# A change to a kernel

A Trainium2 kernel in raw Bass. Each change is traced through the code before it is run; then its result is given, and at the end why.

## The inputs

From the reference program:

~~~python
kernel_name = 'mk_macaron_d1_jaxref_r8_b58ce0'
_drawn_inputs = setup_inputs
def setup_inputs(seed: int=0):
    np.random.seed(seed)
    _w = jnp.asarray
    def _L0_attn_setup():
        import jax, jax.numpy as jnp
        import numpy as np
        D_MODEL, N_HEADS, N_KV, HEAD_DIM, D_LAT = (128, 8, 2, 128, 32)
        N_REP = N_HEADS // N_KV
        B, T = (2, 256)
        key = jax.random.key(seed)
        ks = jax.random.split(key, 8)
        s = lambda fan_in: 1.0 / np.sqrt(fan_in)
        return {'x': jax.random.normal(ks[0], (B, T, D_MODEL), jnp.float32), 'wq': jax.random.normal(ks[1], (D_MODEL, N_HEADS * HEAD_DIM), jnp.float32) * s(D_MODEL), 'wk_down': jax.random.normal(ks[2], (D_MODEL, N_KV * D_LAT), jnp.float32) * s(D_MODEL), 'wv_down': jax.random.normal(ks[3], (D_MODEL, N_KV * D_LAT), jnp.float32) * s(D_MODEL), 'wk_up': jax.random.normal(ks[4], (D_LAT, HEAD_DIM), jnp.float32) * s(D_LAT), 'wv_up': jax.random.normal(ks[5], (D_LAT, HEAD_DIM), jnp.float32) * s(D_LAT), 'wo': jax.random.normal(ks[6], (N_HEADS * HEAD_DIM, D_MODEL), jnp.float32) * s(N_HEADS * HEAD_DIM)}
    _L0_attn_in = _L0_attn_setup()
    def _L0_ffn_setup():
        import jax, jax.numpy as jnp
        import numpy as np
        TOP_K = 2
        EPS = 1e-10
        key = jax.random.key(seed)
        k1, k2, k3, k4 = jax.random.split(key, 4)
        B, S, H, E = (4, 256, 128, 8)
        tokens = jax.random.normal(k1, (B, S, H), dtype=jnp.float32)
        router_w = jax.random.normal(k2, (E, H), dtype=jnp.float32) * (1.0 / np.sqrt(H))
        router_b = jax.random.normal(k3, (E,), dtype=jnp.float32) * 0.01
        expert_weights = jax.random.normal(k4, (E, H, H), dtype=jnp.float32) * (1.0 / np.sqrt(H))
        return {'tokens': tokens, 'router_w': router_w, 'router_b': router_b, 'expert_weights': expert_weights}
    _L0_ffn_in = _L0_ffn_setup()
    _d = {'L0_attn_x': _L0_attn_in['x'], 'L0_attn_wq': _L0_attn_in['wq'], 'L0_attn_wk_down': _L0_attn_in['wk_down'], 'L0_attn_wv_down': _L0_attn_in['wv_down'], 'L0_attn_wk_up': _L0_attn_in['wk_up'], 'L0_attn_wv_up': _L0_attn_in['wv_up'], 'L0_attn_wo': _L0_attn_in['wo'], 'L0_ffn_router_w': _L0_ffn_in['router_w'], 'L0_ffn_router_b': _L0_ffn_in['router_b'], 'L0_ffn_expert_weights': _L0_ffn_in['expert_weights']}
    _x0 = _d['L0_attn_x']
    _d['L0_attn_x'] = jax.random.normal(jax.random.fold_in(jax.random.key(seed), 1), (4, 1024, 128), dtype=_x0.dtype)
    del _x0
    return _d
def setup_inputs(seed=0):
    import zlib
    import numpy as np
    out = dict(_drawn_inputs(seed))
    spreads = {}
    factors = {}
    for name, (base, spread) in spreads.items():
        noise = np.random.default_rng([zlib.crc32(name.encode()), seed]).standard_normal(out[name].shape)
        drawn = base * np.exp(spread * noise) if base else spread * noise
        out[name] = jnp.asarray(drawn.astype(out[name].dtype))
    for name, factor in factors.items():
        out[name] = (out[name] * factor).astype(out[name].dtype)
    return out
~~~

## The kernel

This version passes the check below. Parts that the changes do not touch are left out, as marked.

~~~python
from contextlib import ExitStack
import concourse.bass as bass
from concourse import mybir
F32 = mybir.dt.float32
F32R = mybir.dt.float32r
BF16 = mybir.dt.bfloat16
FP16 = mybir.dt.float16
ALU = mybir.AluOpType
ACT = mybir.ActivationFunctionType
AX = mybir.AxisListType
NB, T, D = 4, 1024, 128
P = 128
NT = T // P
CH = 512
NC = T // CH
TC = CH // P
NE = 8
NH, NKV, DL = 8, 2, 32
NR = NH // NKV
NU = NH * NC
SCALE = float(D) ** -0.5
LN_EPS = 1e-5
EPS = 1e-10
# ... lines 24 to 61 stand in the diff
    h, c = divmod(u, NC)
    return h * NBL + (TC - 1 if c == 0 else NBL - 1)
UNIT_ENDS = {last_block(u): u for u in range(NU)}
# ... lines 65 to 72 stand in the diff
def job_slot(j):
    return j * 3 // 2
JOB_AT = {job_slot(j): j for j in range(JOBS)}
ENTRIES = []
for _m in range(NS):
    if _m % NBL == MAX_LEAD - NBL - ROW_LEAD:
        ENTRIES.append(("row", _m // NBL - 1))
# ... lines 80 to 87 stand in the diff
    return not isinstance(b, int) or 0 <= b < NB
def need(engine, semaphore, value):
    if not isinstance(value, int) or value > 0:
        engine.wait_ge(semaphore, value)
# ... lines 92 to 112 left out
def macaron(nc, x, wq, wk_down, wv_down, wk_up, wv_up, wo, router_w, router_b, experts, out):
    ctx = ExitStack()
    with ctx:
        def sb(name, shape, dt=F32):
            return ctx.enter_context(nc.sbuf_tensor(name, shape, dt))
        def sem(name):
            return ctx.enter_context(nc.semaphore(name))
        def sems(name, n):
            return [sem(f"{name}{i}") for i in range(n)]
        bank = [ctx.enter_context(nc.psum_tensor(f"bank{i}", [P, CH], F32)) for i in range(8)]
# ... lines 123 to 127 left out
        half_power = sb("half_power", [P, NT])
# ... lines 129 to 140 left out
        down_hi = sb("down_hi", [P, 2 * NKV * DL], F32R)
        down_lo = sb("down_lo", [P, 2 * NKV * DL], F32R)
        we_hi = sb("we_hi", [P, NE * D], F32R)
        we_lo = sb("we_lo", [P, NE * D], F32R)
        rw_hi = sb("rw_hi", [P, NE], F32R)
        rw_lo = sb("rw_lo", [P, NE], F32R)
        wo_lat = sb("wo_lat", [P, NKV, D])
        x0 = sb("x0", [P, NT, D])
        x1 = sb("x1", [P, NT, D])
# ... lines 150 to 164 stand in the diff
        g_k = sb("g_k", [P, NT, NE])
# ... lines 166 to 173 stand in the diff
        k_lo = sb("k_lo", [NKV * DL, T], F32R)
# ... lines 175 to 191 stand in the diff
        const_step = sem("const_step")
        set_up = sem("set_up")
        prep_pe = sem("prep_pe")
# ... lines 195 to 197 left out
        bn_done = sems("bn_done", 3)
        stat_step = sems("stat_step", 3)
        rstd_step = sems("rstd_step", 3)
        xn_ready = sems("xn_ready", 3)
        xT_psum = sems("xT_psum", 3)
        xhi_ready = sems("xhi_ready", 3)
        xlo_ready = sems("xlo_ready", 3)
        logits_done = sems("logits_done", 2)
# ... lines 206 to 212 stand in the diff
        k_done = sem("k_done")
        v_done = sem("v_done")
        qhi_ready = sem("qhi_ready")
        qlo_ready = sem("qlo_ready")
# ... lines 217 to 223 stand in the diff
        m_merged = sem("m_merged")
        mT_psum = sem("mT_psum")
        mT_ready = sem("mT_ready")
        mlo_ready = sem("mlo_ready")
# ... lines 228 to 234 stand in the diff
        yT_ready = sem("yT_ready")
        attn_done = sem("attn_done")
        x2_ready = sem("x2_ready")
# ... lines 238 to 247 stand in the diff
            sp.dma_start(wk_up_sb[:], wk_up).then_inc(w_loaded, N_DMA)
            sp.dma_start(wv_up_sb[:], wv_up).then_inc(w_loaded, N_DMA)
            sp.dma_start(rw_sb[:], router_w).then_inc(w_loaded, N_DMA)
# ... lines 251 to 272 left out
            def slot(k, s):
# ... lines 274 to 281 left out
                if real(b):
                    if ls == STACK_1:
# ... lines 284 to 304 stand in the diff
        @block.gpsimd
        def _(pool):
            steps = [0]
            def step(ins):
                ins.then_inc(const_step, 1)
                steps[0] += 1
                pool.wait_ge(const_step, steps[0])
# ... lines 312 to 322 left out
            select(mask_kq[:], 0, [[1, P]], -1, ALU.is_ge, MASKED)
# ... lines 324 to 332 stand in the diff
                    h = ls // NBL
# ... lines 334 to 355 stand in the diff
            def copy(dst, src):
                return nc.scalar.activation(dst, src, ACT.Copy)
            act.wait_ge(w_loaded, 9 * N_DMA)
# ... lines 359 to 363 left out
            for n in range(2):
                act.wait_ge(prep_pe, 2 + n)
                copy(wqT[:, cols(n)], bank[1 + n][:]).then_inc(prep_act, 1)
            act.wait_ge(prep_pe, 4)
# ... lines 368 to 398 stand in the diff
            def slot(k, s):
                b, ls = at(k, s + ROW_LEAD)
# ... lines 401 to 407 left out
                if real(b):
# ... lines 409 to 411 left out
                    nc.scalar.activation(prob[:, ls % NP, 0:w], bank[ST + ls % NST][:, 0:w], ACT.Exp,
                                         scale=SCALE).then_inc(p_ready, 1)
            def front(b, s):
# ... lines 415 to 420 stand in the diff
                        need(act, stacked[h], b * N_DMA * (6 if h % NR == 0 else 3))
                    for c in range(NC):
                        act.wait_ge(k_done, b * NC + c + 1)
                        copy(k_hi[:, cols(c)], bank[FB + c][0:NKV * DL, :]).then_inc(khi_ready, 1)
                if 1 <= s - PROJ <= NKV * NC:
                    n = s - PROJ - 1
                    g, c = divmod(n, NC)
                    act.wait_ge(q_done, b * NKV * NC + n + 1)
# ... lines 429 to 435 stand in the diff
                if 0 <= n < NKV * NC:
                    g, c = divmod(n, NC)
                    act.wait_ge(yT_psum, b * NKV * NC + n + 1)
                    copy(yT[:, g, cols(c)], bank[FB + n % NFB][:]).then_inc(yT_ready, 1)
            def back(b, s):
# ... lines 441 to 446 stand in the diff
            V = nc.vector
# ... lines 448 to 457 stand in the diff
            dve.wait_ge(prep_act, 1)
            low(we_lo[:], we_sb[:], we_hi[:]).then_inc(prep_dve, 1)
            dve.wait_ge(prep_act, 2)
            low(down_lo[:], down_sb[:], down_hi[:]).then_inc(prep_dve, 1)
            dve.wait_ge(prep_act, 4)
            low(rw_lo[:], bank[0][:, 2 * DL:2 * DL + NE], rw_hi[:]).then_inc(prep_dve, 1)
# ... lines 464 to 475 stand in the diff
                        if n == 0:
                            dve.wait_ge(bn_done[l], (b + 1) * NT)
# ... lines 478 to 495 stand in the diff
                if n == 2:
# ... lines 497 to 504 stand in the diff
            logits = bank[FB][:, 0:NT * NE].rearrange("p (t e) -> p t e", t=NT)
            def routing(b, f, lo, hi):
                def step(n, op, *args, **kw):
                    if lo <= n < hi:
                        if n == 0:
                            dve.wait_ge(logits_done[f], b + 1)
                        else:
                            dve.wait_ge(gate_step[f], b * GATE_STEPS + n)
                        if n == 13:
                            dve.wait_ge(gate_exp[f], b + 1)
                        op(*args, **kw).then_inc(gate_step[f], 1)
# ... lines 516 to 538 left out
                step(20, V.reciprocal, r[6], r[6])
# ... lines 540 to 595 stand in the diff
                    u = UNIT_ENDS[ls]
# ... lines 597 to 609 stand in the diff
                if real(b) and ls % NBL == NBL - 1:
                    h = ls // NBL
                    dve.wait_ge(mx_red, b * NS + ls + 1)
# ... lines 613 to 615 left out
                if real(b):
                    h, (i, kc) = ls // NBL, MBLOCKS[ls % NBL]
                    w = min(CH, (i + 1) * P - kc * CH)
# ... lines 619 to 632 stand in the diff
            def front(b, s):
                if s == FRONT:
                    dve.wait_ge(x_loaded, (b + 1) * N_DMA)
# ... lines 636 to 642 stand in the diff
                        dve.wait_ge(khi_ready, b * NC + c + 1)
                        low(k_lo[:, cols(c)], bank[FB + c][0:NKV * DL, :], k_hi[:, cols(c)]).then_inc(klo_ready, 1)
                if 2 <= s - PROJ <= NKV * NC + 1:
                    n = s - PROJ - 2
                    g, c = divmod(n, NC)
# ... lines 648 to 654 stand in the diff
                    dve.wait_ge(attn_done, b * NC + c + 1)
                    if c == 0:
                        dve.wait_ge(kept, (b + 1) * N_DMA)
# ... lines 658 to 660 left out
            def back(b, s):
                if s == BACK:
                    dve.wait_ge(x2_ready, (b + 1) * NC)
# ... lines 664 to 670 stand in the diff
            mm = nc.tensor.matmul
# ... lines 672 to 686 left out
            for h in range(NH):
                g, r = divmod(h, NR)
                last = mm(bank[4][r * DL:(r + 1) * DL, g * D:(g + 1) * D], upT[:, DL:2 * DL], wo_sb[:, h, :],
                          start=True, stop=True)
# ... lines 691 to 708 stand in the diff
                last.then_inc(xT_psum[l], 1)
            def three(dst, lhs, rhs):
                mm(dst, lhs[0], rhs[0], start=True, stop=False)
                mm(dst, lhs[0], rhs[1], start=False, stop=False)
# ... lines 713 to 733 stand in the diff
                what, i = ENTRIES[(n - 2) % len(ENTRIES)]
# ... lines 735 to 740 left out
            def maximum(b, ls):
# ... lines 742 to 749 left out
                if diagonal:
                    last = mm(into[:, w - P:w], ident_b[:], mask_qk[:], start=False, stop=True)
                last.then_inc(mx_done, 1)
# ... lines 753 to 785 stand in the diff
                b, ls = at(k, s + ROW_LEAD)
# ... lines 787 to 802 left out
                for back_by in range(PV_LAG + PV_HOLD, PV_LAG - 1, -1):
                    b, ls = at(k, s - back_by)
# ... lines 805 to 825 stand in the diff
                    if n in (1, 2):
                        pe.wait_ge(klo_ready, b * NC + n)
# ... lines 828 to 844 stand in the diff
                        pe.wait_ge(yT_ready, b * NKV * NC + 1)
                    for i in range(TC):
                        last = nc.tensor.transpose(bank[FB + n % NFB][:, i * P:(i + 1) * P],
# ... lines 848 to 850 left out
                if n == NKV * NC:
                    pe.wait_ge(yT_ready, (b + 1) * NKV * NC)
                    for c in range(NC):
                        for i in range(TC):
                            t = c * TC + i
                            for g in range(NKV):
                                last = mm(bank[FB + c + 1][:, i * D:(i + 1) * D], yT[:, g, t * P:(t + 1) * P],
                                          wo_lat[:, g, :], start=g == 0, stop=g == NKV - 1)
                        last.then_inc(attn_done, 1)
            def back(b, s):
# ... lines 861 to 868 stand in the diff
def kernel(**inputs):
# ... lines 870 to 882 left out
~~~

## The check

Each version is built for the chip and then run in the instruction-level simulator with its race detector on. The run must end, and the outputs must be finite and agree with the reference within bounds. A version can fail by a data race, a semaphore race, a deadlock, NaN or inf, wrong values, a read of memory that it has not written, or a refusal by the build. The simulator fills memory that was never written with NaN and refuses most reads of bytes that still belong to an earlier tile. The race detector takes semaphore waits and drains, with what follows from them, as order. Queue order serves between TensorE's matmuls and transposes, except in the row-tile case below; on another engine it does not order a compute instruction's write after an earlier compute instruction's read, whatever the distance. It also counts as data races, when nothing orders them, two engines on one PSUM bank and 32-partition quadrant, reads included; two matmuls from different row tiles of one tiling mode into one bank and quadrant; and two Pool instructions in which different Q7 cores both read or both write the same 16 partitions, the cores being counted from each operand's start partition. A wait on an engine's compute instruction covers its earlier compute instructions. Most reads of SBUF or PSUM bytes last written under another tensor's name are refused, padding included.

## Change 1, to the kernel above

~~~diff
--- before.py
+++ after.py
@@ -24,38 +24,39 @@
 MASKED = -1e30
 MROW = 3 * DL
 KROWS = MROW + 2
-VCOLS = 3 * DL + 1
+VCOLS = DL + 1
 BLOCKS = [(c, j) for c in range(NC) for j in range(TC * (c + 1))]
 MBLOCKS = [(i, k) for i in range(NT) for k in range(i // TC + 1)]
 NBL = len(BLOCKS)
 NS = NH * NBL
 GS = NS // NKV
-MAX_LEAD = 22
-ROW_LEAD = 7
-PV_LAG = 4
+MAX_LEAD = 20
+ROW_LEAD = 6
+PV_LAG = 3
 PV_HOLD = 2
 NORM_LAG = PV_LAG + 1
 NP = 8
 NST = 2
 MX, ST, OB, FB = 0, 2, 4, 5
 NFB = 3
-CUT = 5
+CUT = 4
 JOIN = 5
 KEEP = 12
-FRONT = 11
-BACK = 62
-STACK_1, VPARTS_1 = 3, 3 + PV_LAG
-POWER, XN, XT, XLO = 4, 5, 6, 7
-LOGITS, ROUTE, Y, PICK = 9, 10, 11, 3
+FRONT = 5
+BACK = 39
+STACK_1, VALUES_1 = 3, 3 + PV_LAG
+POWER, XN, XT, XLO = 4, 6, 9, 10
+XT_STEP = 2
+LOGITS, ROUTE, PICK = 14, 16, 3
 ROUTE_SLOTS = 4
-LN1 = FRONT + Y + 28
-PROJ = LN1 + 9
+Y = [18, 34]
+LN1 = FRONT + Y[0] + 25
+PROJ = LN1 + XT + XT_STEP + 3
 STACK_0 = PROJ + 7
+HALF = NE // 2
 STAT_STEPS = 7
 GATE_STEPS = 25
 N_DMA = 16
-TILE_STEPS = NE + 1
-COMB = NT * TILE_STEPS
 JOBS = 2 * NT
 CONST_STEPS = 9
 def last_block(u):
@@ -65,8 +66,9 @@
 def offset(s):
     c, j = BLOCKS[s % NBL]
     return max(0, j - TC * c) * P
-def on_pool(s):
-    return s % 24 != 23
+def diagonal(s):
+    c, j = BLOCKS[s % NBL]
+    return j >= TC * c
 def values_slot(s):
     n = BLOCKS[s % NBL][1]
     return s + max(0, PV_HOLD - n) + PV_LAG
@@ -80,8 +82,6 @@
     ENTRIES.append(("block", _m))
 ENTRY = {e: n for n, e in enumerate(ENTRIES)}
 assert len(ENTRIES) % 2 == 0
-def splits(s, pool):
-    return sum(on_pool(i) == pool for i in range(s + 1))
 def at(k, s):
     return k + s // NS if s // NS else k, s % NS
 def real(b):
@@ -150,15 +150,15 @@
         x1_kept = sb("x1_kept", [P, NT, D])
         x2 = sb("x2", [P, NT, D])
         x3 = sb("x3", [P, NT, D])
-        stats = sb("stats", [P, NT, 6])
-        neg_mean = sb("neg_mean", [P, NT])
-        diff = sb("diff", [P, NT])
-        var_eps = sb("var_eps", [P, NT])
-        rstd = sb("rstd", [P, NT])
-        shift = sb("shift", [P, NT])
+        stats = sb("stats", [P, 3, NT, 6])
+        neg_mean = sb("neg_mean", [P, 3, NT])
+        diff = sb("diff", [P, 3, NT])
+        var_eps = sb("var_eps", [P, 3, NT])
+        rstd = sb("rstd", [P, 3, NT])
+        shift = sb("shift", [P, 3, NT])
         xn = sb("xn", [P, NT, D])
-        xT_hi = sb("xT_hi", [P, T], F32R)
-        xT_lo = sb("xT_lo", [P, T], F32R)
+        xT_hi = sb("xT_hi", [P, 2, T], F32R)
+        xT_lo = sb("xT_lo", [P, 2, T], F32R)
         g_l = sb("g_l", [P, NT, NE])
         g_s = sb("g_s", [P, NT, NE])
         g_e = sb("g_e", [P, NT, NE])
@@ -166,8 +166,10 @@
         g_1 = sb("g_1", [P, NT, NE])
         g_2 = sb("g_2", [P, NT, NE])
         g_r = sb("g_r", [P, 8, NT])
-        gate = sb("gate", [P, NT, NE])
-        odd_sum = sb("odd_sum", [P, 2, D])
+        gate = sb("gate", [P, 2, NT, NE])
+        dve_sum = sb("dve_sum", [P, 2, 2, D])
+        scaled = sb("scaled", [P, 2, 2, 2, D])
+        pair_sum = sb("pair_sum", [P, 2, 2, D])
         q_hi = sb("q_hi", [P, NKV, T], F32R)
         q_lo = sb("q_lo", [P, NKV, T], F32R)
         k_hi = sb("k_hi", [NKV * DL, T], F32R)
@@ -175,17 +177,14 @@
         q_stack = sb("q_stack", [KROWS, NH, T], F32R)
         k_stack = sb("k_stack", [KROWS, NKV, T], F32R)
         v_lat = sb("v_lat", [P, NT, NKV, DL])
-        v_parts = sb("v_parts", [P, NT, NKV, VCOLS + 1], BF16)
-        v_rest = sb("v_rest", [P, NT, DL])
+        v_use = sb("v_use", [P, NT, NKV, VCOLS])
         m_part = sb("m_part", [P, NH, 2, NT])
         m_fin = sb("m_fin", [P, NH, NT])
         mT = sb("mT", [NT, NH, P])
         mT_hi = sb("mT_hi", [NT, NH, P], F32R)
         mT_lo = sb("mT_lo", [NT, NH, P], F32R)
         prob = sb("prob", [P, NP, CH])
-        prob_lo = sb("prob_lo", [P, NP, CH], FP16)
         rden = sb("rden", [P, 2, TC])
-        o_sum = sb("o_sum", [P, 2, TC, DL])
         y_lat = sb("y_lat", [P, NT, NH, DL])
         yT = sb("yT", [P, NKV, T])
         w_loaded = sem("w_loaded")
@@ -206,7 +205,10 @@
         gate_step = sems("gate_step", 2)
         gate_exp = sems("gate_exp", 2)
         y_done = sems("y_done", 2)
-        comb = sems("comb", 2)
+        dve_picked = sems("dve_picked", 2)
+        act_picked = sems("act_picked", 2)
+        pair_step = sems("pair_step", 2)
+        tile_done = sems("tile_done", 2)
         stored = sem("stored")
         kept = sem("kept")
         q_done = sem("q_done")
@@ -217,7 +219,7 @@
         khi_ready = sem("khi_ready")
         klo_ready = sem("klo_ready")
         v_ready = sem("v_ready")
-        v_step = sems("v_step", NKV)
+        v_placed = sems("v_placed", NKV)
         stacked = sems("stacked", NH)
         mx_done = sem("mx_done")
         mx_red = sem("mx_red")
@@ -228,7 +230,6 @@
         m_row = sems("m_row", 2)
         st_done = sem("st_done")
         p_ready = sem("p_ready")
-        split_done = {True: sem("split_pool"), False: sem("split_dve")}
         pv_done = sem("pv_done")
         norm_step = sem("norm_step")
         yT_psum = sem("yT_psum")
@@ -238,10 +239,12 @@
         CREDIT = 1
         def per_expert(ap):
             return ap.unsqueeze(2).to_broadcast([P, NT, NE])
-        def upper_half(s, w):
-            return prob[:, s % NP, :].bitcast(BF16)[:, 1:2 * w:2]
         def cols(c):
             return slice(c * CH, (c + 1) * CH)
+        def others_tiles(b, f):
+            if f == 0:
+                return (b - 2) * NT + CREDIT
+            return min(b + 3, NB) * NT if isinstance(b, int) else (b + 3) * NT
         block = ctx.enter_context(nc.Block())
         @block.sync
         def _(sp):
@@ -284,21 +287,23 @@
                         stack(b, 1)
                     if ls == KEEP:
                         need(sp, x2_ready, b * NC)
-                        sp.wait_ge(comb[0], (b + 1) * COMB)
+                        sp.wait_ge(tile_done[0], (b + 1) * NT)
                         sp.dma_start(x1_kept[:], x1[:]).then_inc(kept, N_DMA)
             def front(b, s):
                 if s == FRONT:
-                    need(sp, comb[0], b * COMB)
-                    sp.dma_start(x0[:], x[bass.ds(b, 1)].rearrange("o (t p) d -> p (o t) d", p=P))\
+                    tokens = x[bass.ds(b, 1)].rearrange("o (t p) d -> p (o t) d", p=P)
+                    need(sp, tile_done[0], b * NT)
+                    sp.dma_start(x0[:], tokens)\
                         .then_inc(x_loaded, N_DMA)
                 if s == STACK_0:
                     stack(b, 0)
             def join(b, s):
                 pass
             def back(b, s):
-                if s == BACK + Y + job_slot(JOBS - 1) + PICK + 2:
-                    sp.wait_ge(comb[1], (b + 1) * COMB + CREDIT)
-                    sp.dma_start(out[bass.ds(b, 1)].rearrange("o (t p) d -> p (o t) d", p=P), x3[:])\
+                if s == BACK + Y[1] + job_slot(JOBS - 1) + PICK + 1:
+                    tokens = out[bass.ds(b, 1)].rearrange("o (t p) d -> p (o t) d", p=P)
+                    sp.wait_ge(tile_done[1], (b + 1) * NT + CREDIT)
+                    sp.dma_start(tokens, x3[:])\
                         .then_inc(stored, N_DMA)
             timeline(sp, slot, front, join, back)
             sp.wait_ge(stored, NB * N_DMA + CREDIT)
@@ -324,9 +329,30 @@
             assert steps[0] == CONST_STEPS
             def norm_power(b, l):
                 pool.wait_ge(stat_step[l], (b + 1) * STAT_STEPS)
-                nc.gpsimd.tensor_tensor(rstd[:], var_eps[:], half_power[:], ALU.pow).then_inc(rstd_step[l], 1)
+                nc.gpsimd.tensor_tensor(rstd[:, l], var_eps[:, l], half_power[:], ALU.pow).then_inc(rstd_step[l], 1)
                 pool.wait_ge(rstd_step[l], b * 2 + 1)
-                nc.gpsimd.tensor_tensor(shift[:], neg_mean[:], rstd[:], ALU.mult).then_inc(rstd_step[l], 1)
+                nc.gpsimd.tensor_tensor(shift[:, l], neg_mean[:, l], rstd[:, l], ALU.mult).then_inc(rstd_step[l], 1)
+            def finish_tile(b, f, t, dst):
+                if t == 0:
+                    if f == 1:
+                        pool.wait_ge(stored, b * N_DMA + CREDIT)
+                    else:
+                        need(pool, kept, b * N_DMA)
+                both = pair_sum[:, t % 2]
+                step = b * 2 * NT + 2 * t
+                pool.wait_ge(act_picked[f], (b * NT + t + 1) * HALF)
+                nc.gpsimd.tensor_tensor(both, scaled[:, t % 2, 0], scaled[:, t % 2, 1], ALU.add)\
+                    .then_inc(pair_step[f], 1)
+                pool.wait_ge(dve_picked[f], (b * NT + t + 1) * HALF)
+                pool.wait_ge(pair_step[f], step + 1)
+                nc.gpsimd.tensor_tensor(both, both, dve_sum[:, t % 2], ALU.add).then_inc(pair_step[f], 1)
+                pool.wait_ge(pair_step[f], step + 2)
+                nc.gpsimd.tensor_tensor(dst[:, t, :], pair_sum[:, t % 2, 0], pair_sum[:, t % 2, 1], ALU.add)\
+                    .then_inc(tile_done[f], 1)
+            def expert_piece(b, f, n, dst):
+                j = JOB_AT.get(n - PICK)
+                if j is not None and j % 2:
+                    finish_tile(b, f, j // 2, dst)
             def slot(k, s):
                 b, ls = at(k, s + ROW_LEAD)
                 if ls % NBL == 0 and real(b):
@@ -334,22 +360,18 @@
                     pool.wait_ge(mT_ready, b * 2 * NH + 2 * h + 2)
                     nc.gpsimd.tensor_tensor(mT_lo[:, h, :], mT[:, h, :], mT_hi[:, h, :].bitcast(F32),
                                             ALU.subtract).then_inc(mlo_ready, 1)
-                b, ls = at(k, s)
-                if real(b) and on_pool(ls):
-                    w = CH - offset(ls)
-                    pool.wait_ge(p_ready, b * NS + ls + 1)
-                    nc.gpsimd.tensor_tensor(prob_lo[:, ls % NP, 0:w], prob[:, ls % NP, 0:w],
-                                            upper_half(ls, w), ALU.subtract).then_inc(split_done[True], 1)
             def front(b, s):
                 if s == FRONT + POWER:
                     norm_power(b, 0)
                 if s == LN1 + POWER:
                     norm_power(b, 1)
+                expert_piece(b, 0, s - FRONT - Y[0], x1)
             def join(b, s):
                 pass
             def back(b, s):
                 if s == BACK + POWER:
                     norm_power(b, 2)
+                expert_piece(b, 1, s - BACK - Y[1], x3)
             timeline(pool, slot, front, join, back)
         @block.scalar
         def _(act):
@@ -368,31 +390,52 @@
             copy(aq_hi[:], bank[3][:, 0:NH * DL]).then_inc(prep_act, 1)
             act.wait_ge(prep_pe, 5)
             copy(wo_lat[:].rearrange("p g n -> p (g n)"), bank[4][:, 0:NKV * D]).then_inc(prep_act, 1)
-            def normalise(b, l, src, c):
-                if c == 0:
+            def normalise(b, l, src, n):
+                if n == 0:
                     act.wait_ge(rstd_step[l], b * 2 + 2)
-                for t in range(c * TC, (c + 1) * TC):
-                    nc.scalar.activation(xn[:, t, :], src[:, t, :], ACT.Identity, bias=shift[:, t:t + 1],
-                                         scale=rstd[:, t:t + 1]).then_inc(xn_ready[l], 1)
+                    if l == 0:
+                        need(act, xT_psum[1], b * NC)
+                    elif l == 1:
+                        act.wait_ge(xT_psum[0], (b + 1) * NC)
+                        need(act, xT_psum[2], (b - 1) * NC)
+                    else:
+                        act.wait_ge(xT_psum[0], min(b + 3, NB) * NC if isinstance(b, int) else (b + 3) * NC)
+                        act.wait_ge(xT_psum[1], min(b + 2, NB) * NC if isinstance(b, int) else (b + 2) * NC)
+                for t in range(2 * n, 2 * n + 2):
+                    nc.scalar.activation(xn[:, t, :], src[:, t, :], ACT.Identity, bias=shift[:, l, t:t + 1],
+                                         scale=rstd[:, l, t:t + 1]).then_inc(xn_ready[l], 1)
             def high_part(b, l, c):
                 if c == 0:
                     if l == 0:
                         need(act, v_done, b)
-                        need(act, y_done[1], (b - 2) * JOBS + CREDIT)
                     elif l == 1:
                         act.wait_ge(y_done[0], (b + 1) * JOBS)
-                    elif isinstance(b, int):
-                        act.wait_ge(v_done, min(b + 3, NB))
+                    else:
                         act.wait_ge(y_done[1], b * JOBS + CREDIT)
-                    else:
-                        act.wait_ge(v_done, b + 3)
                 act.wait_ge(xT_psum[l], b * NC + c + 1)
-                copy(xT_hi[:, cols(c)], bank[FB + c][:]).then_inc(xhi_ready[l], 1)
+                copy(xT_hi[:, l // 2, cols(c)], bank[FB + c][:]).then_inc(xhi_ready[l], 1)
             def norm_piece(b, l, src, n):
-                if n in (XN, XN + 1):
+                if 0 <= n - XN < NT // 2:
                     normalise(b, l, src, n - XN)
-                if n in (XT, XT + 1):
-                    high_part(b, l, n - XT)
+                if n in (XT, XT + XT_STEP):
+                    high_part(b, l, (n - XT) // XT_STEP)
+            def expert_piece(b, f, n):
+                j = JOB_AT.get(n - PICK)
+                if j is None or j % 2 == 0:
+                    return
+                t = j // 2
+                if t == 0:
+                    act.wait_ge(gate_step[f], (b + 1) * GATE_STEPS)
+                    need(act, tile_done[1 - f], others_tiles(b, f))
+                if t < 2:
+                    need(act, tile_done[f], b * NT + f * CREDIT)
+                else:
+                    act.wait_ge(tile_done[f], b * NT + t - 1 + f * CREDIT)
+                act.wait_ge(y_done[f], b * JOBS + j + 1 + f * CREDIT)
+                for i in range(HALF):
+                    nc.scalar.activation(scaled[:, t % 2, i // 2, i % 2, :], bank[FB + j % NFB][:, i * D:(i + 1) * D],
+                                         ACT.Copy, scale=gate[:, f, t, HALF + i:HALF + i + 1])\
+                        .then_inc(act_picked[f], 1)
             def gate_exponent(b, f):
                 act.wait_ge(gate_step[f], b * GATE_STEPS + 3)
                 nc.scalar.activation(g_e[:], g_s[:], ACT.Exp).then_inc(gate_exp[f], 1)
@@ -415,6 +458,7 @@
                 norm_piece(b, 0, x0, s - FRONT)
                 if s == FRONT + ROUTE:
                     gate_exponent(b, 0)
+                expert_piece(b, 0, s - FRONT - Y[0])
                 norm_piece(b, 1, x1, s - LN1)
                 if s == PROJ:
                     for h in range(NH):
@@ -429,7 +473,7 @@
                     copy(q_hi[:, g, cols(c)], bank[FB + (n + 2) % NFB][:]).then_inc(qhi_ready, 1)
                 if s == PROJ + NKV * NC + 1:
                     act.wait_ge(v_done, b + 1)
-                    need(act, v_step[1], b * 4)
+                    need(act, v_placed[1], b)
                     copy(v_lat[:].rearrange("p t g l -> p (t g l)"), bank[FB][:]).then_inc(v_ready, 1)
             def join(b, s):
                 n = s - JOIN
@@ -441,6 +485,7 @@
                 norm_piece(b, 2, x2, s - BACK)
                 if s == BACK + ROUTE:
                     gate_exponent(b, 1)
+                expert_piece(b, 1, s - BACK - Y[1])
             timeline(act, slot, front, join, back)
         @block.vector
         def _(dve):
@@ -448,10 +493,10 @@
             for e in range(NE):
                 V.memset(rank[:, e:e + 1], float(NE - e)).then_inc(set_up, 1)
             V.memset(m_part[:], -3e38).then_inc(set_up, 1)
-            V.memset(v_parts[:, :, :, VCOLS - 1:VCOLS], 1.0).then_inc(set_up, 1)
+            V.memset(v_use[:, :, :, DL:VCOLS], 1.0).then_inc(set_up, 1)
             V.memset(k_stack[MROW:KROWS, :, :].bitcast(F32), -1.0).then_inc(set_up, 1)
             V.memset(g_r[:, 0, :], 0.0).then_inc(y_done[1], CREDIT)
-            V.memset(g_r[:, 1, :], 0.0).then_inc(comb[1], CREDIT)
+            V.memset(g_r[:, 1, :], 0.0).then_inc(tile_done[1], CREDIT)
             V.memset(g_r[:, 2, :], 0.0).then_inc(stored, CREDIT)
             def low(dst, src, hi):
                 return V.tensor_tensor(dst, src, hi.bitcast(F32), ALU.subtract)
@@ -464,12 +509,12 @@
             dve.wait_ge(prep_act, 7)
             low(aq_lo[:], bank[3][:, 0:NH * DL], aq_hi[:]).then_inc(prep_dve, 1)
             dve.wait_ge(set_up, NE + 3)
-            dve.wait_ge(comb[1], CREDIT)
+            dve.wait_ge(tile_done[1], CREDIT)
             dve.wait_ge(y_done[1], CREDIT)
             dve.wait_ge(stored, CREDIT)
             def halves(l, src, tiles):
                 for t in tiles:
-                    V.bn_stats(stats[:, t, :], src[:, t, :]).then_inc(bn_done[l], 1)
+                    V.bn_stats(stats[:, l, t, :], src[:, t, :]).then_inc(bn_done[l], 1)
             def statistics(b, l, lo, hi):
                 def step(n, op, *args, **kw):
                     if lo <= n < hi:
@@ -478,18 +523,18 @@
                         else:
                             dve.wait_ge(stat_step[l], b * STAT_STEPS + n)
                         op(*args, **kw).then_inc(stat_step[l], 1)
-                mean_e, sq_e, mean_o, sq_o = (stats[:, :, i] for i in (1, 2, 4, 5))
-                step(0, V.tensor_tensor, neg_mean[:], mean_e, mean_o, ALU.add)
-                step(1, V.tensor_tensor, diff[:], mean_e, mean_o, ALU.subtract)
-                step(2, V.tensor_tensor, diff[:], diff[:], diff[:], ALU.mult)
-                step(3, V.tensor_tensor, var_eps[:], sq_e, sq_o, ALU.add)
-                step(4, V.tensor_scalar, diff[:], diff[:], 0.25, LN_EPS, ALU.mult, ALU.add)
-                step(5, V.scalar_tensor_tensor, out=var_eps[:], in0=var_eps[:], scalar=1.0 / D, in1=diff[:],
+                mean_e, sq_e, mean_o, sq_o = (stats[:, l, :, i] for i in (1, 2, 4, 5))
+                step(0, V.tensor_tensor, neg_mean[:, l], mean_e, mean_o, ALU.add)
+                step(1, V.tensor_tensor, diff[:, l], mean_e, mean_o, ALU.subtract)
+                step(2, V.tensor_tensor, diff[:, l], diff[:, l], diff[:, l], ALU.mult)
+                step(3, V.tensor_tensor, var_eps[:, l], sq_e, sq_o, ALU.add)
+                step(4, V.tensor_scalar, diff[:, l], diff[:, l], 0.25, LN_EPS, ALU.mult, ALU.add)
+                step(5, V.scalar_tensor_tensor, out=var_eps[:, l], in0=var_eps[:, l], scalar=1.0 / D, in1=diff[:, l],
                      op0=ALU.mult, op1=ALU.add)
-                step(6, V.tensor_scalar, neg_mean[:], neg_mean[:], -0.5, None, ALU.mult)
+                step(6, V.tensor_scalar, neg_mean[:, l], neg_mean[:, l], -0.5, None, ALU.mult)
             def low_part(b, l, c):
                 dve.wait_ge(xhi_ready[l], b * NC + c + 1)
-                low(xT_lo[:, cols(c)], bank[FB + c][:], xT_hi[:, cols(c)]).then_inc(xlo_ready[l], 1)
+                low(xT_lo[:, l // 2, cols(c)], bank[FB + c][:], xT_hi[:, l // 2, cols(c)]).then_inc(xlo_ready[l], 1)
             def norm_piece(b, l, src, n):
                 if l != 1 and n in (0, 1):
                     halves(l, src, range(n * TC, (n + 1) * TC))
@@ -497,8 +542,8 @@
                     statistics(b, l, 0, 4)
                 if n == 3:
                     statistics(b, l, 4, STAT_STEPS)
-                if n in (XLO, XLO + 1):
-                    low_part(b, l, n - XLO)
+                if n in (XLO, XLO + XT_STEP):
+                    low_part(b, l, (n - XLO) // XT_STEP)
             r = [g_r[:, i, :] for i in range(8)]
             rank_b = rank[:].unsqueeze(1).to_broadcast([P, NT, NE])
             bias_b = rb_sb[:].unsqueeze(1).to_broadcast([P, NT, NE])
@@ -540,56 +585,37 @@
                 step(21, V.tensor_scalar, r[7], r[5], EPS, 1.0, ALU.mult, ALU.add)
                 step(22, V.tensor_tensor, r[7], r[7], r[6], ALU.mult)
                 step(23, V.tensor_tensor, r[7], r[7], r[4], ALU.mult)
-                step(24, V.tensor_tensor, gate[:], g_l[:], per_expert(r[7]), ALU.mult)
-            def combine(b, f, j, src, dst):
-                t, half = divmod(j, 2)
-                done = b * COMB + f * CREDIT + t * TILE_STEPS
-                if j == 0:
+                step(24, V.tensor_tensor, gate[:, f], g_l[:], per_expert(r[7]), ALU.mult)
+            def combine(b, f, j, src):
+                t = j // 2
+                if t == 0:
                     dve.wait_ge(gate_step[f], (b + 1) * GATE_STEPS)
-                    if f == 1:
-                        dve.wait_ge(stored, b * N_DMA + CREDIT)
+                    need(dve, tile_done[1 - f], others_tiles(b, f))
+                if t < 2:
+                    need(dve, tile_done[f], b * NT + f * CREDIT)
+                else:
+                    dve.wait_ge(tile_done[f], b * NT + t - 1 + f * CREDIT)
+                dve.wait_ge(y_done[f], b * JOBS + j + 1 + f * CREDIT)
+                for e in range(HALF):
+                    y = bank[FB + j % NFB][:, e * D:(e + 1) * D]
+                    w = gate[:, f, t, e:e + 1]
+                    acc = dve_sum[:, t % 2, e % 2, :]
+                    if e >= 2:
+                        dve.wait_ge(dve_picked[f], (b * NT + t) * HALF + e - 1)
+                    if e == 1:
+                        ins = V.tensor_scalar(acc, y, w, None, ALU.mult)
                     else:
-                        need(dve, kept, b * N_DMA)
-                dve.wait_ge(y_done[f], b * JOBS + j + 1 + f * CREDIT)
-                for e in range(NE // 2):
-                    ee = half * NE // 2 + e
-                    if ee >= 2:
-                        dve.wait_ge(comb[f], done + ee - 1)
-                    y = bank[FB + j % NFB][:, e * D:(e + 1) * D]
-                    w = gate[:, t, ee:ee + 1]
-                    odd = odd_sum[:, t % 2, :]
-                    if ee == 1:
-                        ins = V.tensor_scalar(odd, y, w, None, ALU.mult)
-                    else:
-                        acc = odd if ee % 2 else dst[:, t, :]
-                        ins = V.scalar_tensor_tensor(out=acc, in0=y, scalar=w, in1=acc if ee else src[:, t, :],
+                        ins = V.scalar_tensor_tensor(out=acc, in0=y, scalar=w, in1=acc if e else src[:, t, :],
                                                      op0=ALU.mult, op1=ALU.add)
-                    ins.then_inc(comb[f], 1)
-            def finish_tile(b, f, t, dst):
-                dve.wait_ge(comb[f], b * COMB + f * CREDIT + t * TILE_STEPS + NE)
-                V.tensor_tensor(dst[:, t, :], dst[:, t, :], odd_sum[:, t % 2, :], ALU.add).then_inc(comb[f], 1)
+                    ins.then_inc(dve_picked[f], 1)
             def expert_piece(b, f, n, src, dst):
-                if n - PICK in JOB_AT:
-                    combine(b, f, JOB_AT[n - PICK], src, dst)
-                j = JOB_AT.get(n - PICK - 1)
-                if j is not None and j % 2:
-                    finish_tile(b, f, j // 2, dst)
+                j = JOB_AT.get(n - PICK)
+                if j is not None and j % 2 == 0:
+                    combine(b, f, j, src)
                 j = JOB_AT.get(n - PICK - 2)
                 if j is not None and j % 2 and f == 0:
-                    dve.wait_ge(comb[0], b * COMB + (j // 2 + 1) * TILE_STEPS)
+                    dve.wait_ge(tile_done[0], b * NT + j // 2 + 1)
                     halves(1, dst, [j // 2])
-            def value_parts(b, g):
-                part = [v_parts[:, :, g, n * DL:(n + 1) * DL] for n in range(3)]
-                if g == 0:
-                    dve.wait_ge(v_ready, b + 1)
-                need(dve, pv_done, (b - 1) * NS + (g + 1) * GS)
-                V.tensor_copy(part[0], v_lat[:, :, g, :]).then_inc(v_step[g], 1)
-                dve.wait_ge(v_step[g], b * 4 + 1)
-                V.tensor_tensor(v_rest[:], v_lat[:, :, g, :], part[0], ALU.subtract).then_inc(v_step[g], 1)
-                dve.wait_ge(v_step[g], b * 4 + 2)
-                V.tensor_copy(part[1], v_rest[:]).then_inc(v_step[g], 1)
-                dve.wait_ge(v_step[g], b * 4 + 3)
-                V.tensor_tensor(part[2], v_rest[:], part[1], ALU.subtract).then_inc(v_step[g], 1)
             def slot(k, s):
                 b, ls = at(k, s - NORM_LAG)
                 if real(b) and ls in UNIT_ENDS:
@@ -597,13 +623,11 @@
                     h, c = divmod(u, NC)
                     dve.wait_ge(pv_done, b * NS + ls + 1)
                     o = bank[OB][:, 0:TC * VCOLS].rearrange("p (t v) -> p t v", t=TC)
-                    V.tensor_reduce(out=o_sum[:, u % 2], in_=o[:, :, 0:3 * DL].rearrange("p t (n l) -> p t l n", n=3),
-                                    op=ALU.add, axis=AX.X).then_inc(norm_step, 1)
-                    V.reciprocal(rden[:, u % 2, :], o[:, :, 3 * DL]).then_inc(norm_step, 1)
-                    dve.wait_ge(norm_step, b * 3 * NU + 3 * u + 2)
+                    V.reciprocal(rden[:, u % 2, :], o[:, :, DL]).then_inc(norm_step, 1)
+                    dve.wait_ge(norm_step, b * 2 * NU + 2 * u + 1)
                     if u == 0:
                         need(dve, yT_psum, b * NKV * NC)
-                    V.tensor_tensor(y_lat[:, c * TC:(c + 1) * TC, h, :], o_sum[:, u % 2],
+                    V.tensor_tensor(y_lat[:, c * TC:(c + 1) * TC, h, :], o[:, :, 0:DL],
                                     rden[:, u % 2, :].unsqueeze(2).to_broadcast([P, TC, DL]), ALU.mult)\
                         .then_inc(norm_step, 1)
                 b, ls = at(k, s + MAX_LEAD - 1)
@@ -619,14 +643,13 @@
                     dve.wait_ge(mx_done, b * NS + ls + 1)
                     V.reduce_max(m_part[:, h, kc, i:i + 1], bank[MX + ENTRY["block", ls] % 2][:, 0:w], AX.X).then_inc(mx_red, 1)
                 b, ls = at(k, s)
-                if real(b) and not on_pool(ls):
-                    w = CH - offset(ls)
-                    dve.wait_ge(p_ready, b * NS + ls + 1)
-                    V.tensor_tensor(prob_lo[:, ls % NP, 0:w], prob[:, ls % NP, 0:w], upper_half(ls, w),
-                                    ALU.subtract).then_inc(split_done[False], 1)
-                b, ls = at(k, s)
-                if real(b) and ls == VPARTS_1:
-                    value_parts(b, 1)
+                if real(b) and ls == VALUES_1:
+                    place_values(b, 1)
+            def place_values(b, g):
+                if g == 0:
+                    dve.wait_ge(v_ready, b + 1)
+                need(dve, pv_done, (b - 1) * NS + (g + 1) * GS)
+                V.tensor_copy(v_use[:, :, g, 0:DL], v_lat[:, :, g, :]).then_inc(v_placed[g], 1)
             def route_slice(b, f, n):
                 per = -(-GATE_STEPS // ROUTE_SLOTS)
                 routing(b, f, n * per, min(GATE_STEPS, (n + 1) * per))
@@ -636,7 +659,7 @@
                 norm_piece(b, 0, x0, s - FRONT)
                 if 0 <= s - FRONT - ROUTE < ROUTE_SLOTS:
                     route_slice(b, 0, s - FRONT - ROUTE)
-                expert_piece(b, 0, s - FRONT - Y, x0, x1)
+                expert_piece(b, 0, s - FRONT - Y[0], x0, x1)
                 norm_piece(b, 1, x1, s - LN1)
                 if s == PROJ + 1:
                     for c in range(NC):
@@ -648,7 +671,7 @@
                     dve.wait_ge(qhi_ready, b * NKV * NC + n + 1)
                     low(q_lo[:, g, cols(c)], bank[FB + (n + 2) % NFB][:], q_hi[:, g, cols(c)]).then_inc(qlo_ready, 1)
                 if s == STACK_0:
-                    value_parts(b, 0)
+                    place_values(b, 0)
             def join(b, s):
                 c = s - JOIN - NKV * NC - 1
                 if 0 <= c < NC:
@@ -664,7 +687,7 @@
                 norm_piece(b, 2, x2, s - BACK)
                 if 0 <= s - BACK - ROUTE < ROUTE_SLOTS:
                     route_slice(b, 1, s - BACK - ROUTE)
-                expert_piece(b, 1, s - BACK - Y, x2, x3)
+                expert_piece(b, 1, s - BACK - Y[1], x2, x3)
             timeline(dve, slot, front, join, back)
         @block.tensor
         def _(pe):
@@ -691,18 +714,19 @@
             last.then_inc(prep_pe, 1)
             pe.wait_ge(prep_act, 8)
             pe.wait_ge(prep_dve, 4)
+            def layer_read(f, batches):
+                need(pe, dve_picked[f], batches * NT * HALF)
+                need(pe, act_picked[f], batches * NT * HALF)
             def transposes(b, l, c):
                 if l == 0 and c == 0:
-                    need(pe, comb[1], (b - 2) * COMB + CREDIT)
                     need(pe, v_ready, b)
                     need(pe, qlo_ready, b * NKV * NC)
                     need(pe, x2_ready, (b - 1) * NC)
-                if l == 2 and c == 0 and isinstance(b, int):
-                    need(pe, comb[1], b * COMB + CREDIT)
+                if l == 1 and c == 0:
+                    need(pe, gate_step[1], (b - 2) * GATE_STEPS + 1)
+                if l == 2 and c == 0:
+                    layer_read(0, min(b + 3, NB) if isinstance(b, int) else b + 3)
                     pe.wait_ge(x2_ready, (b + 1) * NC)
-                if l == 2 and c == 0 and not isinstance(b, int):
-                    pe.wait_ge(v_ready, b + 3)
-                    pe.wait_ge(qlo_ready, (b + 3) * NKV * NC)
                 pe.wait_ge(xn_ready[l], b * NT + (c + 1) * TC)
                 for i in range(TC):
                     last = nc.tensor.transpose(bank[FB + c][:, i * P:(i + 1) * P], xn[:, c * TC + i, :], ident[:])
@@ -713,21 +737,26 @@
                 return mm(dst, lhs[1], rhs[0], start=False, stop=True)
             def both(hi, lo, *at):
                 return hi[at], lo[at]
-            def x_part(t):
-                return both(xT_hi, xT_lo, slice(None), slice(t * P, (t + 1) * P))
+            def x_part(f, t):
+                return both(xT_hi, xT_lo, slice(None), f, slice(t * P, (t + 1) * P))
             def router(b, f, l):
                 pe.wait_ge(xlo_ready[l], (b + 1) * NC)
                 for t in range(NT):
-                    last = three(bank[FB][:, t * NE:(t + 1) * NE], x_part(t), (rw_hi[:], rw_lo[:]))
+                    last = three(bank[FB][:, t * NE:(t + 1) * NE], x_part(f, t), (rw_hi[:], rw_lo[:]))
                 last.then_inc(logits_done[f], 1)
             def expert_products(b, f, j):
                 t, half = divmod(j, 2)
                 if j >= NFB:
-                    t0, half0 = divmod(j - NFB, 2)
-                    pe.wait_ge(comb[f], b * COMB + f * CREDIT + t0 * TILE_STEPS + (half0 + 1) * NE // 2)
+                    t, half = divmod(j - NFB, 2)
+                    pe.wait_ge(act_picked[f] if half else dve_picked[f], (b * NT + t + 1) * HALF)
+                    t, half = divmod(j, 2)
                 elif j == 0:
                     pe.wait_ge(gate_step[f], b * GATE_STEPS + 1)
-                three(bank[FB + j % NFB][:], x_part(t), both(we_hi, we_lo, slice(None), cols(half)))\
+                    if f == 1:
+                        batches = min(b + 3, NB) if isinstance(b, int) else b + 3
+                        pe.wait_ge(v_ready, batches)
+                        pe.wait_ge(qlo_ready, batches * NKV * NC)
+                three(bank[FB + j % NFB][:], x_part(f, t), both(we_hi, we_lo, slice(None), cols(half)))\
                     .then_inc(y_done[f], 1)
             def bank_of(b, entry):
                 n = ENTRY[entry]
@@ -753,33 +782,26 @@
             def scores(b, ls):
                 h, (c, j) = ls // NBL, BLOCKS[ls % NBL]
                 off = offset(ls)
-                w = CH - off
-                diagonal = j >= TC * c
                 if ls % NBL == 0:
                     pe.wait_ge(m_row[h % 2], (b * NH // 2 + h // 2 + 1) * 2 * N_DMA)
                 need(pe, p_ready, b * NS + ls - NST + 1)
-                last = mm(bank[ST + ls % NST][:, 0:w], k_stack[:, h // NR, j * P:(j + 1) * P],
-                          q_stack[:, h, c * CH + off:(c + 1) * CH], start=True, stop=not diagonal)
-                if diagonal:
+                last = mm(bank[ST + ls % NST][:, 0:CH - off], k_stack[:, h // NR, j * P:(j + 1) * P],
+                          q_stack[:, h, c * CH + off:(c + 1) * CH], start=True, stop=not diagonal(ls))
+                if diagonal(ls):
                     last = mm(bank[ST + ls % NST][:, 0:P], ident_b[:], mask_kq[:], start=False, stop=True)
                 last.then_inc(st_done, 1)
             def values(b, ls):
                 h, (c, j) = ls // NBL, BLOCKS[ls % NBL]
                 off = offset(ls)
-                w = CH - off
                 first, final = j == 0, ls in UNIT_ENDS
                 if ls % GS == 0:
-                    pe.wait_ge(v_step[ls // GS], (b + 1) * 4)
-                mine = on_pool(ls)
-                pe.wait_ge(split_done[mine], b * splits(NS - 1, mine) + splits(ls, mine))
+                    pe.wait_ge(v_placed[ls // GS], b + 1)
+                pe.wait_ge(p_ready, b * NS + ls + 1)
                 if first:
-                    need(pe, norm_step, (b * NU + h * NC + c) * 3)
-                v = v_parts[:, j, h // NR, 0:VCOLS]
-                hi = upper_half(ls, w)
+                    need(pe, norm_step, (b * NU + h * NC + c) * 2)
                 for n, i in enumerate(range(off // P, TC)):
-                    acc = bank[OB][:, i * VCOLS:(i + 1) * VCOLS]
-                    mm(acc, hi[:, n * P:(n + 1) * P], v, start=first and i == 0, stop=False, skip_group_check=True)
-                    last = mm(acc, prob_lo[:, ls % NP, n * P:(n + 1) * P], v, start=False,
+                    last = mm(bank[OB][:, i * VCOLS:(i + 1) * VCOLS], prob[:, ls % NP, n * P:(n + 1) * P],
+                              v_use[:, j, h // NR, :], start=first and i == 0,
                               stop=final and i == TC - 1, skip_group_check=True)
                 last.then_inc(pv_done, 1)
             def slot(k, s):
@@ -805,21 +827,21 @@
                     if real(b) and values_slot(ls) == ls + back_by:
                         values(b, ls)
             def norm_piece(b, l, n):
-                if n in (XT, XT + 1):
-                    transposes(b, l, n - XT)
+                if n in (XT, XT + XT_STEP):
+                    transposes(b, l, (n - XT) // XT_STEP)
             def front(b, s):
                 norm_piece(b, 0, s - FRONT)
                 if s == FRONT + LOGITS:
                     router(b, 0, 0)
-                if s - FRONT - Y in JOB_AT:
-                    expert_products(b, 0, JOB_AT[s - FRONT - Y])
+                if s - FRONT - Y[0] in JOB_AT:
+                    expert_products(b, 0, JOB_AT[s - FRONT - Y[0]])
                 norm_piece(b, 1, s - LN1)
                 nk = NKV * DL
                 if s == PROJ:
                     pe.wait_ge(xlo_ready[1], (b + 1) * NC)
                     for c in range(NC):
                         three(bank[FB + c][0:nk, :], (down_hi[:, 0:nk], down_lo[:, 0:nk]),
-                              both(xT_hi, xT_lo, slice(None), cols(c))).then_inc(k_done, 1)
+                              both(xT_hi, xT_lo, slice(None), 0, cols(c))).then_inc(k_done, 1)
                 if 1 <= s - PROJ <= NKV * NC:
                     n = s - PROJ - 1
                     g, c = divmod(n, NC)
@@ -828,17 +850,19 @@
                     elif n == 3:
                         pe.wait_ge(qlo_ready, b * NKV * NC + 1)
                     three(bank[FB + (n + 2) % NFB][:], both(aq_hi, aq_lo, slice(None), slice(g * P, (g + 1) * P)),
-                          both(xT_hi, xT_lo, slice(None), cols(c))).then_inc(q_done, 1)
+                          both(xT_hi, xT_lo, slice(None), 0, cols(c))).then_inc(q_done, 1)
                 if s == PROJ + NKV * NC + 1:
                     pe.wait_ge(qlo_ready, b * NKV * NC + 2)
                     for t in range(NT):
-                        last = three(bank[FB][:, t * nk:(t + 1) * nk], x_part(t), (down_hi[:, nk:], down_lo[:, nk:]))
+                        last = three(bank[FB][:, t * nk:(t + 1) * nk], x_part(0, t), (down_hi[:, nk:], down_lo[:, nk:]))
                     last.then_inc(v_done, 1)
             def join(b, s):
                 n = s - JOIN
                 if n == 0:
-                    pe.wait_ge(norm_step, (b + 1) * NU * 3)
-                    need(pe, comb[1], b * COMB + CREDIT)
+                    pe.wait_ge(norm_step, (b + 1) * NU * 2)
+                    need(pe, tile_done[1], b * NT + CREDIT)
+                    pe.wait_ge(v_ready, min(b + 2, NB) if isinstance(b, int) else b + 2)
+                    pe.wait_ge(qlo_ready, (min(b + 2, NB) if isinstance(b, int) else b + 2) * NKV * NC)
                 if 0 <= n < NKV * NC:
                     g, c = divmod(n, NC)
                     if n == NFB:
@@ -861,8 +885,8 @@
                 norm_piece(b, 2, s - BACK)
                 if s == BACK + LOGITS:
                     router(b, 1, 2)
-                if s - BACK - Y in JOB_AT:
-                    expert_products(b, 1, JOB_AT[s - BACK - Y])
+                if s - BACK - Y[1] in JOB_AT:
+                    expert_products(b, 1, JOB_AT[s - BACK - Y[1]])
             timeline(pe, slot, front, join, back)
 _INS = ["L0_attn_x", "L0_attn_wq", "L0_attn_wk_down", "L0_attn_wv_down", "L0_attn_wk_up", "L0_attn_wv_up",
         "L0_attn_wo", "L0_ffn_router_w", "L0_ffn_router_b", "L0_ffn_expert_weights"]
~~~

### Trace

1. Hunks in order.
- Constants: VCOLS 97→33, MAX_LEAD 20, ROW_LEAD 6, PV_LAG 3, CUT 4, FRONT 5, BACK 39, XT/XLO two slots apart, Y=[18,34], HALF=4. `on_pool`/`splits` go, `diagonal(s)` arrives.
- SBUF: stats, neg_mean, diff, var_eps, rstd, shift gain an l index; xT_hi/lo and gate gain an f index; dve_sum, scaled, pair_sum, v_use are new; odd_sum, v_parts, v_rest, prob_lo, o_sum go.
- Semaphores: comb becomes dve_picked, act_picked, pair_step, tile_done; v_step becomes v_placed; split_done goes.
- SP: load, keep and store wait on tile_done.
- Pool: prob split goes, `finish_tile` arrives.
- ACT: xn in pairs of tiles, four scaled copies per odd job.
- DVE: four accumulations per even job, one v copy, two norm instructions.
- PE: one fp32 PV matmul per 128 columns; FB bank waits rewritten.

2. Slots. NBL=12, NS=96. `others_tiles` and `min(b+3, NB)` imply front(k+1), join(k-1), back(k-1) in iteration k; `timeline` itself is left out. Front: load 5, transposes 14 and 16, router 19, routing 21–24, jobs 23–45, picks 26–48, LN1 = 48, LN1 transposes 57 and 59, PROJ = 62, STACK_0 = 69. Back: statistics 41–42, power 43, xn 45–48, transposes 48 and 50, router 53, routing 55–58, jobs 73–95, picks to 98, store 99. Slot 99 runs 4 past 95, CUT is 4; the old store was 100 with CUT 5. The constants agree.

3. Are FB banks reused too early? f=0 jobs end at 45; l=2 transposes at 48 call `layer_read(0, ...)`, all picks through batch b+2. Job 14 is picked by DVE at 47 and job 15 by ACT at 48, ahead of ACT's own back work. l=1 transposes at 57 wait `gate_step[1]` at (b-2)*25+1, the first step of back(k-1), which has read the logits. f=1 job 0 waits v_ready and qlo_ready for b+3 batches, reached about slots 67–68, before 73. Join then waits tile_done[1] at b*NT+1, and front l=0 waits `x2_ready, (b - 1) * NC`. Every handover has a wait; where join is missing (k=0) there is no earlier back either.

4. Within a layer, job j≥3 waits the picks of job j-3. j=3 (slot 4) waits dve_picked ≥ (b*8+1)*4, job 0 picked at slot 3. j=4 (slot 6) waits act_picked of job 1, picked at 4. j=15 (slot 22) waits job 12, picked at 21. Each bank is read by one engine per job, so within a job ACT and DVE never share a bank here.

5. Tile sums. Does Pool overwrite pair_sum still being read? Its first add at t waits act_picked ≥ (b*NT+t+1)*4; ACT, for t≥2, had waited tile_done ≥ b*NT+t-1 (+CREDIT), thus tile t-2 is finished, its read of pair_sum and scaled included. For t<2, ACT waits b*NT and, at t=0, `others_tiles`. With f=0, b=k+1 that is (k-1)*8+1, all of back(k-2); with f=1, b=k-1 it is (k+2)*8. DVE takes the same waits before dve_sum. pair_step rises by two a tile: step+1, step+2 match b*16+2t.

6. DVE chain: e=2 waits (b*8+t)*4+1, e=3 waits +2, so each accumulator's earlier write is complete. Values: dve_sum[0] = src + experts 0 and 2, dve_sum[1] = 1 and 3; scaled adds 4+6 and 5+7; the final add collects all eight. gate index HALF+i fits the odd job's columns 512–1023.

7. x1, x3, x0. Pool waits `kept` (f=0) or `stored` (f=1) at t=0. Readers of old x1 on ACT and DVE precede their picks of the new batch, which Pool waits for. Load of x0 waits tile_done[0] ≥ b*8, covering every reader. The credits on tile_done[1], y_done[1] and stored come from DVE memsets; Pool's first f=1 tile waits stored ≥ 1, the last of the three, so tile_done[1] cannot be met by a foreign increment first.

8. xn has one buffer and three users. l=0 waits xT_psum[1] ≥ b*NC, and that PE work follows the preceding l=2 transposes. l=1 waits xT_psum[0] and xT_psum[2] ≥ (b-1)*NC, reached at 50 before 54. l=2 waits xT_psum[0] for b+3 and xT_psum[1] for b+2. In the last iteration both are met early, but ACT's own `high_part` had waited the previous xT_psum[2]. xT half 0 is guarded by v_done or y_done[0], half 1 by `y_done[1], b * JOBS + CREDIT`; DVE's lo write follows through xhi_ready.

9. Small statistics. Writing neg_mean[:, 1] follows Pool's earlier read since bn_stats waited tile_done[0], a later Pool increment. For l=2, DVE's f=1 tile 2 waited tile_done[1] after that norm_power. Overwriting rstd/shift follows ACT's reads through act_picked. gate[:, f] is rewritten after tile_done of the previous batch of that f was seen by DVE.

10. Attention. n=0,1,2 of a unit fall at +5, +4, +3, the same slot, in rising order. `values` waits p_ready ≥ b*NS+ls+1 and v_placed ≥ b+1, and reads fp32 prob and v_use directly. Four slices of 33 fill 132 fp32 of bank OB; `start` is on the first only, so the others overwrite cleared bits. DVE reads column 32 for the reciprocal, waits 2u+1, multiplies; the next unit waits 2 per unit, and join 2*NU. One PSUM input per DVE instruction.

11. v_use: the ones column is a DVE memset ahead of `place_values`. Group 1 at ls=6 waits pv_done ≥ b*96, the last PV being at slot 2; group 0 at 69 waits k*96+48, PV at 50. v_lat rewriting waits v_placed[1] ≥ b. prob's rewrite guard is in lines 409–411, left out and unaltered.

12. Row lead: 20-12-6 = 2, so row h-1 precedes block 12h+2, issued at 12(h-1)-6, its own slot. The last block of a head is reduced at 12h-8, two slots before. ENTRIES stay 104, even.

13. Deadlock? Slot 48 PE needs ACT 48 (job 15), which needs y_done from 45 and a tile from about 42; ACT 54 needs Pool 52, needing DVE 50–51, needing Pool 48. All point backward or to earlier calls in a slot.

14. Legality: Pool touches SBUF only, with [P,2,128] shapes. `ACT.Copy` takes a [P,1] scale; the Trainium skill on activation tables lets scale be a per-partition pointer whatever the function. Space: about 14.4 KB leave and 19.5 KB arrive, against a rough 194 KiB of 208; some tensors are left out.

15. No fault found. The riskiest new access is Pool's overwrite of pair_sum, shared by both layers, closed by `need(act, tile_done[1 - f], others_tiles(b, f))` and the act_picked wait. Some risk remains in the hidden timeline. The forecast is that it passes.

Verdict before the run: it passes the check (chance of passing: 80 in 100).

### Result

The version passed the check.

## Why change 1 passed

A near version failed with a data race:

~~~text
PsumBankConflict: PSUM bank conflict (core 0): DVE READ(bank5) and the earlier Activation READ(bank5) both use PSUM bank 5, partitions 0-31, and nothing orders them: the earlier instruction is Activation instruction #20 and engine DVE is only synchronized with Activation instructions through #19.
Prior Instruction I-981 : ACT Activation wait:S[y_done0]>=1 out=[dt.float32@scaled_set:[[1024, 128], [1, 128]]] in=[dt.float32@bank5_set+256:[[512, 128], [1, 128]], 0, dt.float32@gate_set+2:[[128, 128], [1, 1]], 0] func=ActivationFunctionType.Copy  update:S[act_picked0]++1
[cut]
~~~

From that version to this one (the hunks that bear on the fault; 4 others are left out):

~~~diff
--- before.py
+++ after.py
@@ -421,8 +422,8 @@
             def expert_piece(b, f, n):
                 j = JOB_AT.get(n - PICK)
-                if j is None:
+                if j is None or j % 2 == 0:
                     return
-                t, half = divmod(j, 2)
-                if j == 0:
+                t = j // 2
+                if t == 0:
                     act.wait_ge(gate_step[f], (b + 1) * GATE_STEPS)
                     need(act, tile_done[1 - f], others_tiles(b, f))
@@ -432,8 +433,8 @@
                     act.wait_ge(tile_done[f], b * NT + t - 1 + f * CREDIT)
                 act.wait_ge(y_done[f], b * JOBS + j + 1 + f * CREDIT)
-                for i in range(2):
-                    e = half * NE // 2 + 2 + i
-                    nc.scalar.activation(scaled[:, t % 2, half, i, :], bank[FB + j % NFB][:, (2 + i) * D:(3 + i) * D],
-                                         ACT.Copy, scale=gate[:, f, t, e:e + 1]).then_inc(act_picked[f], 1)
+                for i in range(HALF):
+                    nc.scalar.activation(scaled[:, t % 2, i // 2, i % 2, :], bank[FB + j % NFB][:, i * D:(i + 1) * D],
+                                         ACT.Copy, scale=gate[:, f, t, HALF + i:HALF + i + 1])\
+                        .then_inc(act_picked[f], 1)
             def gate_exponent(b, f):
                 act.wait_ge(gate_step[f], b * GATE_STEPS + 3)
@@ -587,6 +588,6 @@
                 step(24, V.tensor_tensor, gate[:, f], g_l[:], per_expert(r[7]), ALU.mult)
             def combine(b, f, j, src):
-                t, half = divmod(j, 2)
-                if j == 0:
+                t = j // 2
+                if t == 0:
                     dve.wait_ge(gate_step[f], (b + 1) * GATE_STEPS)
                     need(dve, tile_done[1 - f], others_tiles(b, f))
@@ -596,20 +597,21 @@
                     dve.wait_ge(tile_done[f], b * NT + t - 1 + f * CREDIT)
                 dve.wait_ge(y_done[f], b * JOBS + j + 1 + f * CREDIT)
-                for e in range(2):
+                for e in range(HALF):
                     y = bank[FB + j % NFB][:, e * D:(e + 1) * D]
-                    w = gate[:, f, t, half * NE // 2 + e:half * NE // 2 + e + 1]
-                    acc = dve_sum[:, t % 2, e, :]
-                    if half:
-                        dve.wait_ge(dve_picked[f], (b * JOBS + j) * 2 - 1 + e)
-                    if half == 0 and e == 1:
+                    w = gate[:, f, t, e:e + 1]
+                    acc = dve_sum[:, t % 2, e % 2, :]
+                    if e >= 2:
+                        dve.wait_ge(dve_picked[f], (b * NT + t) * HALF + e - 1)
+                    if e == 1:
                         ins = V.tensor_scalar(acc, y, w, None, ALU.mult)
                     else:
-                        ins = V.scalar_tensor_tensor(out=acc, in0=y, scalar=w, in1=acc if half else src[:, t, :],
+                        ins = V.scalar_tensor_tensor(out=acc, in0=y, scalar=w, in1=acc if e else src[:, t, :],
                                                      op0=ALU.mult, op1=ALU.add)
                     ins.then_inc(dve_picked[f], 1)
             def expert_piece(b, f, n, src, dst):
-                if n - PICK in JOB_AT:
-                    combine(b, f, JOB_AT[n - PICK], src)
-                j = JOB_AT.get(n - PICK - 3)
+                j = JOB_AT.get(n - PICK)
+                if j is not None and j % 2 == 0:
+                    combine(b, f, j, src)
+                j = JOB_AT.get(n - PICK - 2)
                 if j is not None and j % 2 and f == 0:
                     dve.wait_ge(tile_done[0], b * NT + j // 2 + 1)
@@ -746,5 +748,7 @@
                 t, half = divmod(j, 2)
                 if j >= NFB:
-                    bank_freed(f, b * JOBS + j - NFB + 1)
+                    t, half = divmod(j - NFB, 2)
+                    pe.wait_ge(act_picked[f] if half else dve_picked[f], (b * NT + t + 1) * HALF)
+                    t, half = divmod(j, 2)
                 elif j == 0:
                     pe.wait_ge(gate_step[f], b * GATE_STEPS + 1)
~~~

The easiest place to break is the FB bank that holds a finished expert job: a tile's eight gated products, four to a job, are now shared between ACT and DVE. What keeps them apart is `if j is None or j % 2 == 0:` with its `return` on ACT, and `if j is not None and j % 2 == 0:` before `combine(b, f, j, src)` on DVE. Each job's bank thus has one reading engine.

In the near version both engines took every job: ACT read `(2 + i) * D` onward and DVE `e * D` of the same `bank[FB + j % NFB]`. Both waited for the job's `y_done`, and none of their other printed waits ordered one's read of that job after the other's. The message shows this for job 0: ACT waits `S[y_done0]>=1`, reads `bank5_set+256` with `gate_set+2`, and DVE reads bank 5 unordered. The columns are disjoint, which does not help. The rule, stated in the check and by the Trainium skill's PSUM page, counts bank and 32-partition quadrant, reads included; that page reports that the hardware raises an error for it.

Bank reuse keeps the order. Jobs j and j-3 have opposite parity, so the other engine reads next. PE first waits `act_picked[f] if half else dve_picked[f]` at `(b * NT + t + 1) * HALF` for job j-3, and the next reader waits for PE's `y_done`.

The trace in hindsight. The forecast was right. Step 4 decided it: "Each bank is read by one engine per job", with PE's wait on job j-3. Its numbers recount: job 0 is picked at slot 3 before job 3 at slot 4, job 1 at 4 before job 4 at 6, job 12 at 21 before job 15 at 22. No step that the pass rests on was found false. Step 12 has a slip: slot 12h-8, from `at(k, s + MAX_LEAD - 1)`, is where DVE waits for `mx_red` of a head's last block, so the reduction itself comes earlier, and its margin is only larger. Step 15 put the main risk on `pair_sum`; the near run shows it lay in the shared FB banks, which step 4 had already closed. Step 2's reading of CUT and of which batch each part serves rested on the left-out `timeline`; step 11's guard on prob stood in left-out lines, and step 14's total of 194 KiB was a guess. The pass settles those doubts for the simulator.

To carry over. When a change divides the reading of a matmul result between ScalarE and VectorE, check that they never read one PSUM bank and quadrant unordered, even at disjoint columns, and that the bank's next matmul waits for the engine that read it last.
